# A change to a kernel

A Trainium2 kernel in raw Bass. Each change is traced through the code before it is run; then its result is given, and at the end why.

## The inputs

From the reference program:

~~~python
kernel_name = 'mk_adj_resnorm_d2_adj_r2_864c64'
~~~

The reference program's inputs, by name, type and shape:

~~~text
x: float32 [16, 512, 128]
adj: float32 [16, 512, 512]
L1_gnn_w_se: float32 [3, 128]
L1_gnn_b_se: float32 [3]
L1_gnn_conv1_w: float32 [128, 128, 1]
L1_gnn_bn1_g: float32 [128]
L1_gnn_bn1_b: float32 [128]
L1_gnn_bn1_m: float32 [128]
L1_gnn_bn1_v: float32 [128]
L1_gnn_conv2_w: float32 [128, 128, 17]
L1_gnn_bn2_g: float32 [128]
L1_gnn_bn2_b: float32 [128]
L1_gnn_bn2_m: float32 [128]
L1_gnn_bn2_v: float32 [128]
L1_gnn_w_msg: float32 [128, 128]
L1_gnn_b_msg: float32 [128]
L1_gnn_w_ih: float32 [384, 256]
L1_gnn_b_ih: float32 [384]
L1_gnn_w_hh: float32 [384, 128]
L1_gnn_b_hh: float32 [384]
~~~

## The kernel

This version passes the check below. Parts that the changes do not touch are left out, as marked.

~~~python
from contextlib import ExitStack
import numpy as np
import concourse.bass as bass
from concourse import mybir
F32 = mybir.dt.float32
F32R = mybir.dt.float32r
ALU = mybir.AluOpType
ACT = mybir.ActivationFunctionType
AX = mybir.AxisListType
B, N, D = 16, 512, 128
T = N // 128
SE = 3
TAPS = 17
PAD = TAPS // 2
HT = (TAPS + 1) // 2
HALF = N // 2
HW = HALF + PAD
EPS = 1e-5
MIN_NORM = 1e-15
MAX_NORM = 1.0 - 0.004
ARTANH_MAX = float(np.float32(1 - 1e-07))
SERIES_BELOW = 0.25
SERIES = [1.0 / (2 * k + 1) for k in range(8)]
(V_G1, V_B1, V_M1, V_V1, V_G2, V_B2, V_M2, V_V2, V_IR, V_IZ, V_IN, V_HR, V_HZ, V_HN, V_SE) = range(15)
N_VEC = 15
(C_MU, C_NU, C_AA, C_BA, C_CA, C_AB, C_BB, C_CB) = range(8)
(W_SC1, W_BI1, W_SC2, W_BI2, W_HR, W_HZ, W_N, W_HHN, W_NU, W_T1, W_T2, W_T3, W_T4) = range(13)
# ... lines 28 to 42 left out
def build(nc, x, adj_t, w_conv2, w_gru, w_small, vectors, b_msg, rows_const, ident_in, out):
    with ExitStack() as ctx:
        def sem(name):
            return ctx.enter_context(nc.semaphore(name))
        def sb(name, shape, dt=F32, where=ctx):
            return where.enter_context(nc.sbuf_tensor(name, shape, dt))
        def psum(name):
            return ctx.enter_context(nc.psum_tensor(name, [128, 512], F32))
        bank_a = [psum("bank_a0"), psum("bank_a1")]
        bank_c = psum("bank_c")
        bank_p = psum("bank_p")
        bank_x = psum("bank_x")
        bank_y = psum("bank_y")
# ... lines 56 to 58 left out
        adj_hi = sb("adj_hi", [128, T, N], F32R)
        adj_lo = sb("adj_lo", [128, T, N], F32R)
        conv_hi = sb("conv_hi", [128, 3, HT, 128], F32R)
        conv_lo = sb("conv_lo", [128, 3, HT, 128], F32R)
        gru_hi = sb("gru_hi", [128, 9, 128], F32R)
        gru_lo = sb("gru_lo", [128, 9, 128], F32R)
        small_hi = sb("small_hi", [128, 3, 128], F32R)
        small_lo = sb("small_lo", [128, 3, 128], F32R)
        ident = sb("ident", [128, 128])
        vec = sb("vec", [128, N_VEC])
# ... lines 69 to 75 stand in the diff
        xt = sb("xt", [128, T, 128])
        xt_hi = sb("xt_hi", [128, T, 128], F32R)
        xt_lo = sb("xt_lo", [128, T, 128], F32R)
        supp = sb("supp", [128, N])
        supp_sq = sb("supp_sq", [128, T, 128])
        ss = sb("ss", [128, T])
        norm0 = sb("norm0", [128, T])
# ... lines 83 to 86 left out
        y1 = sb("y1", [128, T, 128])
        st1 = sb("st1", [128, T, 6])
        mv1 = sb("mv1", [128, 3, T])
        ve1 = sb("ve1", [128, T])
# ... lines 91 to 94 left out
        x1t_lo = [sb(f"x1t_lo{i}", [128, N], F32R) for i in range(2)]
        h = sb("h", [128, 3, HW])
# ... lines 97 to 111 stand in the diff
        am_lo = sb("am_lo", [128, T, N], F32R)
        msg = sb("msg", [128, T, 128])
# ... lines 114 to 124 left out
        xc_hi = sb("xc_hi", [128, N], F32R)
        xc_lo = sb("xc_lo", [128, N], F32R)
# ... lines 127 to 135 left out
        y2 = sb("y2", [128, T, 128])
        st2 = sb("st2", [128, T, 6])
        mv2 = sb("mv2", [128, 3, T])
# ... lines 139 to 157 stand in the diff
        xr_dram = x.rearrange("b (t p) d -> b p t d", p=128)
        adj_dram = adj_t.rearrange("b (t p) i -> b p t i", p=128)
        out_dram = out.rearrange("b (t p) d -> b p t d", p=128)
        def row_of(dram, b):
            return dram[b] if isinstance(b, int) else dram[bass.ds(b, 1)].rearrange("a p t d -> (a p) t d")
        def cast_r(ap):
            return ap
# ... lines 165 to 199 stand in the diff
                store(n - 3, 0)
                load(n + 1, 0)
                store(n - 2, 1)
            load(B - 1, 1)
            for b in range(B - 4, B):
                store(b, b % 2)
            for par in range(2):
# ... lines 207 to 223 stand in the diff
                pool.tensor_tensor(xt[:], x_rows[par][:], a_all, ALU.mult).then_inc(S["xt_done"], 1)
                pool.tensor_tensor(xt_hi[:], x_rows[par][:], a_all, ALU.mult).then_inc(S["xt_hi_done"], 1)
                pool.wait_ge(S["xt_done"], n + 1)
                pool.wait_ge(S["xt_hi_done"], n + 1)
                pool.tensor_tensor(xt_lo[:], xt[:], xt_hi[:].bitcast(F32), ALU.subtract).then_inc(S["xt_lo_done"], 1)
            def adj_low(n, par):
                for t in range(T):
                    pool.wait_ge(S["adj_hi_done"], at(n, T, t + 1))
                    pool.tensor_tensor(adj_lo[:, t, :], adj_sb[par][:, t, :], adj_hi[:, t, :].bitcast(F32),
# ... lines 233 to 239 stand in the diff
                pool.wait_ge(S["nn_done"], t + 1)
                pool.tensor_tensor(xd[:], x1t[par][:], nn[:], ALU.subtract).then_inc(S["xd_done"], 1)
# ... lines 242 to 277 stand in the diff
                    act.wait_ge(S["supp_mm"], n)
                for t in range(T):
# ... lines 280 to 286 stand in the diff
                    act.activation(supp_sq[:, t, :], bank_x[:, t * 128:(t + 1) * 128], ACT.Square,
                                   accum_out=ss[:, t:t + 1]).then_inc(S["ss_done"], 1)
            def front_tanh(n):
                act.wait_ge(S["norm_done"], n + 1)
                act.activation(th[:], norm[:], ACT.Tanh).then_inc(S["th_done"], 1)
            def front_x1t(n, par):
                act.wait_ge(S["x1t_mm"], n + 1)
                act.activation(x1t_hi[par][:], bank_x[:], ACT.Copy)
                act.activation(x1t[par][:], bank_x[:], ACT.Copy).then_inc(S["x1t_out"], 1)
                act.activation(x1_bias[:], bank_x[:], ACT.Identity, bias=der[:, W_BI2:W_BI2 + 1]
                               ).then_inc(S["x1t_out"], 1)
# ... lines 298 to 329 left out
            def main_exp(b, t):
                act.wait_ge(S["dist_mm"], at(b, T, t + 1))
                act.activation(e[:, t, :], bank_a[t % 2][:], ACT.Exp, scale=2.0).then_inc(S["exp_done"], 1)
            def main_amhi(b, t):
                act.wait_ge(S["am_done"], at(b, T, t + 1))
                act.activation(am_hi[:, t, :], e[:, t, :], ACT.Copy).then_inc(S["amhi_done"], 1)
            def main_conv_hi(b):
                act.wait_ge(S["cv_done"], b + 1)
                act.activation(xc_hi[:], cv[:], ACT.Relu).then_inc(S["xc_hi_done"], 1)
# ... lines 339 to 386 stand in the diff
            def small(ins):
                steps[0] += 1
                ins.then_inc(S["small_step"], 1)
                dve.wait_ge(S["small_step"], steps[0])
            for buf in (h, h_hi, h_lo):
# ... lines 392 to 460 stand in the diff
                dve.wait_ge(S["norm_done"], n + 1)
                dve.reciprocal(rnorm[:], norm[:]).then_inc(S["rnorm_done"], 1)
                dve.wait_ge(S["rnorm_done"], n + 1)
                dve.wait_ge(S["th_done"], n + 1)
                dve.scalar_tensor_tensor(fac[:], th[:], MAX_NORM, rnorm[:], ALU.min, ALU.mult).then_inc(S["fac_done"], 1)
            def front_y1(n, par):
                dve.wait_ge(S["fac_done"], n + 1)
                for t in range(T):
                    dve.scalar_tensor_tensor(y1[:, t, :], bank_x[:, t * 128:(t + 1) * 128], fac[:, t:t + 1],
                                             x_rows[par][:, t, :], ALU.mult, ALU.add).then_inc(S["y1_done"], 1)
            def stats(y, st, mv, ve, b, y_sem, y_per, st_sem, mv_sem, ve_sem):
# ... lines 472 to 484 left out
            def front_x1(n, par):
                if not (isinstance(n, int) and n < 2):
                    dve.wait_ge(S["y2_done"], n - 1)
                dve.wait_ge(S["pow_v1"], n + 1)
                for t in range(T):
                    dve.tensor_scalar(x1_rows[par][:, t, :], y1[:, t, :], mv1[:, 0, t:t + 1], rstd1[:, t:t + 1],
                                      ALU.subtract, ALU.mult).then_inc(S["x1_done"], 1)
# ... lines 492 to 501 left out
                dve.tensor_tensor(un[:], bank_p[:], un[:], ALU.add).then_inc(S["npre_done"], 1)
            def tail_o(t):
                dve.wait_ge(S["xd_done"], t + 1)
                dve.wait_ge(S["tz_done"], t + 1)
                dve.scalar_tensor_tensor(xd[:], tz[:], 1.0, xd[:], ALU.add, ALU.mult).then_inc(S["gate_done"], 1)
                dve.wait_ge(S["gate_done"], t + 1)
                dve.scalar_tensor_tensor(o[:], xd[:], 0.5, nn[:], ALU.mult, ALU.add).then_inc(S["o_done"], 1)
            def tail_y2(t, par):
                dve.wait_ge(S["out_mm"], t + 1)
                dve.tensor_tensor(y2[:], bank_w[:].rearrange("p (t d) -> p t d", t=T), x1_rows[par][:], ALU.add
# ... lines 512 to 524 stand in the diff
                dve.wait_ge(S["hhi_done"], b + 1)
                dve.tensor_tensor(h_lo[:, 0:2, :], h[:, 0:2, :], h_hi[:, 0:2, :].bitcast(F32), ALU.subtract
                                  ).then_inc(S["hlo_done"], 1)
                dve.tensor_tensor(h[:, 2, :], h[:, 0, :], h[:, 1, :], ALU.add).then_inc(S["hsum_done"], 1)
# ... lines 529 to 531 left out
                dve.tensor_tensor(h_lo[:, 2, :], h[:, 2, :], h_hi[:, 2, :].bitcast(F32), ALU.subtract
                                  ).then_inc(S["slo_done"], 1)
            def main_q(b):
                dve.wait_ge(S["smix_done"], b + 1)
                dve.scalar_tensor_tensor(q[:], bank_y[:], vec[:, V_SE:V_SE + 1], s_mix[:], ALU.add, ALU.mult
                                         ).then_inc(S["q_done"], 1)
                dve.wait_ge(S["q_done"], b + 1)
                dve.tensor_copy(q_hi[:], q[:]).then_inc(S["qhi_done"], 1)
            def main_dab(b):
                dve.wait_ge(S["qhi_done"], b + 1)
                dve.wait_ge(S["tatb_done"], at(b, 2, 2))
                dve.scalar_tensor_tensor(da[:], q_hi[:].bitcast(F32), rows[:, C_CA:C_CA + 1], ta[:], ALU.mult, ALU.add
                                         ).then_inc(S["da_done"], 1)
# ... lines 545 to 550 stand in the diff
            def main_msglo(b):
                dve.wait_ge(S["msg_hi_done"], b + 1)
                dve.scalar_tensor_tensor(msg_lo[:], msg[:], 0.0, msg_hi[:].bitcast(F32), ALU.max, ALU.subtract
                                         ).then_inc(S["msglo_done"], 1)
            def main_am(b, par, t):
                dve.wait_ge(S["exp_done"], at(b, T, t + 1))
                dve.tensor_tensor(e[:, t, :], e[:, t, :], adj_sb[par][:, t, :], ALU.mult).then_inc(S["am_done"], 1)
            def main_amlo(b, t):
                dve.wait_ge(S["amhi_done"], at(b, T, t + 1))
                dve.tensor_tensor(am_lo[:, t, :], e[:, t, :], am_hi[:, t, :].bitcast(F32), ALU.subtract
                                  ).then_inc(S["amlo_done"], 1)
            def main_conv(b):
# ... lines 563 to 566 left out
                for g in range(2):
                    ins = dve.scalar_tensor_tensor(zv[:, g, :], bank_p[:, 0:HALF], der[:, W_SC2:W_SC2 + 1],
# ... lines 569 to 571 left out
                dve.scalar_tensor_tensor(cv[:].rearrange("p (m g) -> p g m", g=2),
                                         bank_c[:].rearrange("p (g m) -> p g m", g=2), der[:, W_SC2:W_SC2 + 1],
                                         zv, ALU.mult, ALU.add).then_inc(S["cv_done"], 1)
            def main_conv_lo(b):
                dve.wait_ge(S["xc_hi_done"], b + 1)
                dve.scalar_tensor_tensor(xc_lo[:], cv[:], 0.0, xc_hi[:].bitcast(F32), ALU.max, ALU.subtract
                                         ).then_inc(S["xc_lo_done"], 1)
# ... lines 579 to 585 stand in the diff
                main_h(b)
                main_q(b)
                main_msgv(b)
                main_dab(b)
# ... lines 590 to 637 stand in the diff
                pe.matmul(out_ap, w_hi, v_hi, start=start, stop=False)
                pe.matmul(out_ap, w_lo, v_hi, start=False, stop=False)
                return pe.matmul(out_ap, w_hi, v_lo, start=False, stop=stop)
            def front_support(n):
# ... lines 642 to 648 stand in the diff
                pe.wait_ge(S["supp_out"], n + 1)
                for t in range(T):
                    last = pe.transpose(bank_x[:, t * 128:(t + 1) * 128], supp[:, t * 128:(t + 1) * 128], ident[:])
                last.then_inc(S["srow_mm"], 1)
            def front_x1t(n, par):
                for t in range(T):
                    pe.wait_ge(S["x1_done"], at(n, T, t + 1))
                    last = pe.transpose(bank_x[:, t * 128:(t + 1) * 128], x1_rows[par][:, t, :], ident[:])
                last.then_inc(S["x1t_mm"], 1)
            def tail_rows(t):
                pe.wait_ge(S["o_done"], t + 1)
                for k in range(T):
                    last = pe.transpose(bank_w[:, k * 128:(k + 1) * 128], o[:, k * 128:(k + 1) * 128], ident[:])
                last.then_inc(S["out_mm"], 1)
            def conv_part(b, p, which):
# ... lines 664 to 667 left out
                for s in range(HT):
                    last = pe.matmul(out_ap, w[:, p, s, :], v[:, sig, s:s + HALF],
                                     start=which == 0 and s == 0, stop=which == 2 and s == HT - 1)
                return last
            def dist(b, t):
                pe.matmul(bank_a[t % 2][:], da[:, t * 128:(t + 1) * 128], db[:], start=True, stop=True
# ... lines 674 to 680 stand in the diff
                pe.wait_ge(S["x1t_lo_done"], b + 1)
                passes(bank_x[:], small_hi[:, 0, :], small_lo[:, 0, :], xh[:], xl[:]).then_inc(S["conv1_done"], 1)
# ... lines 683 to 689 stand in the diff
                    pe.wait_ge(S["msgv_done"], b)
                for k in range(T):
# ... lines 692 to 722 stand in the diff
                conv_part(b, 0, 1)
                conv_part(b, 0, 2).then_inc(S["conv2_done"], 1)
# ... lines 725 to 761 stand in the diff
    import concourse.bacc as _bacc
# ... lines 763 to 793 left out
~~~

## The check

Each version is built for the chip and then run in the instruction-level simulator with its race detector on. The run must end, and the outputs must be finite and agree with the reference within bounds. A version can fail by a data race, a semaphore race, a deadlock, NaN or inf, wrong values, a read of memory that it has not written, or a refusal by the build. The simulator fills memory that was never written with NaN and refuses most reads of bytes that still belong to an earlier tile.

## Change 1, to the kernel above

~~~diff
--- before.py
+++ after.py
@@ -69,7 +69,6 @@
         rows = sb("rows", [128, 8])
         der = sb("der", [128, 13])
         bmsg = sb("bmsg", [128, T, 128])
-        half_pow = sb("half_pow", [128, T])
         neg_half_pow = sb("neg_half_pow", [128, T])
         art = sb("art", [128, (B + 1) * T])
         x_rows = [sb(f"x_rows{i}", [128, T, 128]) for i in range(2)]
@@ -97,15 +96,18 @@
         h_hi = sb("h_hi", [128, 3, HW], F32R)
         h_lo = sb("h_lo", [128, 3, HW], F32R)
         x1_bias = sb("x1_bias", [128, N])
+        sm = [sb(f"sm{i}", [128, B * T]) for i in range(8)]
+        pow_half = sb("pow_half", [128, B * T])
+        nbias2 = sb("nbias2", [128, T])
         prep = ExitStack()
-        CH = 4
-        NB = B * T // CH
-        x_all = [sb(f"x_all{c}", [128, NB, 128], where=prep) for c in range(CH)]
+        EARLY = 2
+        CHUNKS = [(2, 6), (6, 11), (11, B)]
+        x_all = [sb(f"x_all{c}", [128, (b1 - b0) * T, 128], where=prep) for c, (b0, b1) in enumerate(CHUNKS)]
+        x_sq = [sb(f"x_sq{i}", [128, T, 128], where=prep) for i in range(EARLY)]
         w2_st = sb("w2_st", [128, TAPS, 128], where=prep)
         filt = sb("filt", [128, 2, HT, 128], where=prep)
         gru_st = sb("gru_st", [128, 9, 128], where=prep)
         small_st = sb("small_st", [128, 3, 128], where=prep)
-        sm = [sb(f"sm{i}", [128, B * T], where=prep) for i in range(8)]
         prep.close()
         e = sb("e", [128, T, N])
         am_hi = sb("am_hi", [128, T, N], F32R)
@@ -139,19 +141,19 @@
         ve2 = sb("ve2", [128, T])
         rstd2 = sb("rstd2", [128, T])
         y_out = [sb(f"y_out{i}", [128, T, 128]) for i in range(2)]
-        names = """prep_x0 prep_x1 prep_x2 prep_x3 prep_w2 prep_gru prep_small prep_vec adj_in0 adj_in1
+        names = """prep_x0 prep_x1 prep_x2 prep_rows prep_ident prep_bmsg prep_w2 prep_gru prep_small prep_vec adj_in0 adj_in1
             x_in0 x_in1 stored0 stored1
-            sq_done ssum_done small_step root_done ln_done ln_ready art_done pool_const pad_done
-            vec_step vec_eps vec_pow vec_done filt_done wsplit_hi wsplit_lo
+            sq_early sq_done ssum_early ssum_done ss_ready small_step root_done ln_done ln_ready art_done pool_const pad_done
+            vec_step vec_eps vec_pow vec_done filt_done filt_split conv_hi_done gru_hi_done small_lo_done conv_lo_done gru_lo_done
             xt_done xt_hi_done xt_lo_done adj_hi_done adj_lo_done pow_ns pow_v1 pow_v2 xd_done
             conv1_done se_done msg_mm ghn_mm conv_p1 conv2_done dist_mm supp_mm srow_mm out_mm nmp_mm
             r_mm z_mm n_mm x1t_mm
-            tr_done tz_done h_done smix_done nn_done msg_hi_done ghn_done tatb_done exp_done
+            tr_done tz_done h_done smix_done small_hi_done nn_done msg_hi_done ghn_done tatb_done exp_done
             supp_out ss_done th_done xc_hi_done nm_hi_done x1t_out
             un_done npre_done hhi_done hlo_done hsum_done shi_done slo_done q_done qhi_done da_done dadb_done
             msgv_done msglo_done gate_done o_done am_done amhi_done amlo_done norm_done rnorm_done fac_done
             y1_done st1_done mv1_done ve1_done x1_done cz_done cv_done xc_lo_done
-            y2_done st2_done mv2_done ve2_done out_done nm_lo_done x1t_lo_done""".split()
+            y2_done st2_done mv2_done ve2_done nb2_done out_done nm_lo_done x1t_lo_done""".split()
         S = {n: sem(n) for n in names}
         def at(b, per, k):
             return b * per + k
@@ -165,35 +167,34 @@
         block = ctx.enter_context(nc.Block())
         @block.sync
         def _(sp):
-            def load_x(b, par, turn):
+            def load_x(b, par):
                 sp.dma_start(x_rows[par][:], row_of(xr_dram, b)).then_inc(S[f"x_in{par}"], 16)
-            def load_adj(b, par, turn):
+            def load_adj(b, par):
                 sp.dma_start(adj_sb[par][:], row_of(adj_dram, b)).then_inc(S[f"adj_in{par}"], 16)
             def load(n, par):
                 sp.wait_ge(S["y1_done"], at(n - 2, T, T))
-                load_x(n, par, None)
+                load_x(n, par)
                 sp.wait_ge(S["am_done"], at(n - 2, T, T))
                 sp.wait_ge(S["adj_lo_done"], at(n - 2, T, T))
-                load_adj(n, par, None)
+                load_adj(n, par)
             def store(b, par):
                 sp.wait_ge(S["out_done"], at(b, T, T))
                 sp.dma_start(row_of(out_dram, b), y_out[par][:]).then_inc(S[f"stored{par}"], 16)
-            x_chunks = x.rearrange("(c b) (t p) d -> c p (b t) d", c=CH, p=128)
             sp.dma_start(vec[:], vectors).then_inc(S["prep_vec"], 16)
-            sp.dma_start(rows[:], rows_const).then_inc(S["prep_vec"], 16)
-            for c in range(CH):
-                sp.dma_start(x_all[c][:], x_chunks[c]).then_inc(S[f"prep_x{c}"], 16)
-                if c == 0:
-                    sp.dma_start(small_st[:], w_small).then_inc(S["prep_small"], 16)
-                    sp.dma_start(w2_st[:], w_conv2).then_inc(S["prep_w2"], 16)
-            sp.dma_start(ident[:], ident_in).then_inc(S["prep_vec"], 16)
+            sp.dma_start(rows[:], rows_const).then_inc(S["prep_rows"], 16)
+            load_x(0, 0)
+            load_x(1, 1)
+            load_adj(0, 0)
+            sp.dma_start(small_st[:], w_small).then_inc(S["prep_small"], 16)
+            sp.dma_start(w2_st[:], w_conv2).then_inc(S["prep_w2"], 16)
+            sp.dma_start(ident[:], ident_in).then_inc(S["prep_ident"], 16)
+            sp.dma_start(gru_st[:], w_gru).then_inc(S["prep_gru"], 16)
             sp.dma_start(bmsg[:], b_msg.rearrange("(a c d) -> a c d", a=1, c=1).to_broadcast([128, T, 128])
-                         ).then_inc(S["prep_vec"], 16)
-            load_x(0, 0, None)
-            load_adj(0, 0, None)
-            sp.dma_start(gru_st[:], w_gru).then_inc(S["prep_gru"], 16)
-            load_x(1, 1, None)
-            load_adj(1, 1, None)
+                         ).then_inc(S["prep_bmsg"], 16)
+            for c, (b0, b1) in enumerate(CHUNKS):
+                sp.dma_start(x_all[c][:], x[b0:b1].rearrange("b (t p) d -> p (b t) d", p=128)
+                             ).then_inc(S[f"prep_x{c}"], 16)
+            load_adj(1, 1)
             load(2, 0)
             with sp.Fori(3, B - 1, 2) as n:
                 load(n, 1)
@@ -207,17 +208,21 @@
                 sp.wait_ge(S[f"stored{par}"], 16 * (B // 2))
         @block.gpsimd
         def _(pool):
-            pool.memset(half_pow[:], 0.5).then_inc(S["pool_const"], 1)
+            pool.memset(pow_half[:], 0.5).then_inc(S["pool_const"], 1)
             pool.memset(neg_half_pow[:], -0.5).then_inc(S["pool_const"], 1)
             pool.wait_ge(S["pool_const"], 2)
             pool.wait_ge(S["vec_eps"], 2)
             pool.tensor_tensor(der[:, W_T3:W_T3 + 2], der[:, W_T1:W_T1 + 2], neg_half_pow[:, 0:2], ALU.pow
                                ).then_inc(S["vec_pow"], 1)
+            def roots(part, b0, b1):
+                pool.wait_ge(S["ss_ready"], part)
+                c = slice(b0 * T, b1 * T)
+                pool.tensor_tensor(sm[1][:, c], sm[0][:, c], pow_half[:, c], ALU.pow).then_inc(S["root_done"], 1)
             def xt_split(n, par, turn):
                 pool.wait_ge(S[f"x_in{par}"], turn)
-                if isinstance(n, int) and n == 0:
-                    pool.wait_ge(S["art_done"], 1)
-                else:
+                if isinstance(n, int):
+                    pool.wait_ge(S["art_done"], 1 if n < EARLY else 2)
+                if not (isinstance(n, int) and n == 0):
                     pool.wait_ge(S["supp_mm"], n)
                 a = art[:, n * T:(n + 1) * T] if isinstance(n, int) else art[:, bass.ds(n * T, T)]
                 a_all = a.unsqueeze(2).to_broadcast([128, T, 128])
@@ -233,7 +238,7 @@
                                        ALU.subtract).then_inc(S["adj_lo_done"], 1)
             def front_pows(n):
                 pool.wait_ge(S["ss_done"], at(n, T, T))
-                pool.tensor_tensor(norm0[:], ss[:], half_pow[:], ALU.pow).then_inc(S["pow_ns"], 1)
+                pool.tensor_tensor(norm0[:], ss[:], pow_half[:, 0:T], ALU.pow).then_inc(S["pow_ns"], 1)
                 pool.wait_ge(S["ve1_done"], n + 1)
                 pool.tensor_tensor(rstd1[:], ve1[:], neg_half_pow[:], ALU.pow).then_inc(S["pow_v1"], 1)
             def tail_xd(t, par):
@@ -242,36 +247,44 @@
             def tail_pow(t):
                 pool.wait_ge(S["ve2_done"], t + 1)
                 pool.tensor_tensor(rstd2[:], ve2[:], neg_half_pow[:], ALU.pow).then_inc(S["pow_v2"], 1)
-            def step(b, par, first=False, last=False, in_turn=None):
+            def step(b, par, first=False, front=True, ahead=None):
                 n, t = b + 1, b - 1
-                if not last:
-                    xt_split(n, 1 - par, in_turn)
                 if not first:
                     tail_xd(t, 1 - par)
-                if not last:
-                    adj_low(n, 1 - par)
+                if front:
                     front_pows(n)
+                if ahead is not None:
+                    xt_split(b + 2, par, ahead)
                 if not first:
                     tail_pow(t)
+                if ahead is not None:
+                    adj_low(b + 2, par)
+            roots(1, 0, EARLY)
+            adj_low(0, 0)
             xt_split(0, 0, 16)
-            adj_low(0, 0)
             front_pows(0)
-            step(0, 0, first=True, in_turn=16)
-            with pool.Fori(1, B - 1, 2) as b:
-                step(b, 1, in_turn=8 * b + 24)
-                step(b + 1, 0, in_turn=8 * b + 24)
-            step(B - 1, 1, last=True)
+            xt_split(1, 1, 16)
+            adj_low(1, 1)
+            roots(2, EARLY, B)
+            step(0, 0, first=True, ahead=32)
+            with pool.Fori(1, B - 3, 2) as b:
+                step(b, 1, ahead=8 * b + 24)
+                step(b + 1, 0, ahead=8 * b + 32)
+            step(B - 3, 1, ahead=16 * (B // 2))
+            step(B - 2, 0)
+            step(B - 1, 1, front=False)
             tail_xd(B - 1, 1)
             tail_pow(B - 1)
         @block.scalar
         def _(act):
-            for c in range(CH):
-                act.wait_ge(S[f"prep_x{c}"], 16)
-                act.activation(x_all[c][:], x_all[c][:], ACT.Square).then_inc(S["sq_done"], 1)
-            act.wait_ge(S["ssum_done"], CH + 1)
-            act.activation(sm[1][:], sm[0][:], ACT.Sqrt).then_inc(S["root_done"], 1)
-            act.wait_ge(S["ln_ready"], 1)
-            act.activation(sm[5][:], sm[4][:], ACT.Ln).then_inc(S["ln_done"], 1)
+            act.wait_ge(S["x_in0"], 16)
+            act.activation(x_sq[0][:], x_rows[0][:], ACT.Square).then_inc(S["sq_early"], 1)
+            act.wait_ge(S["x_in1"], 16)
+            act.activation(x_sq[1][:], x_rows[1][:], ACT.Square).then_inc(S["sq_early"], 1)
+            def logs(part, b0, b1):
+                act.wait_ge(S["ln_ready"], part)
+                c = slice(b0 * T, b1 * T)
+                act.activation(sm[5][:, c], sm[4][:, c], ACT.Ln).then_inc(S["ln_done"], 1)
             def adj_high(n, par, turn):
                 act.wait_ge(S[f"adj_in{par}"], turn)
                 if not (isinstance(n, int) and n == 0):
@@ -280,7 +293,7 @@
                     act.activation(adj_hi[:, t, :], adj_sb[par][:, t, :], ACT.Copy).then_inc(S["adj_hi_done"], 1)
             def front_support(n):
                 act.wait_ge(S["supp_mm"], n + 1)
-                act.activation(supp[:], bank_y[:], ACT.Copy).then_inc(S["supp_out"], 1)
+                act.activation(supp[:], bank_p[:], ACT.Copy).then_inc(S["supp_out"], 1)
             def front_squares(n):
                 act.wait_ge(S["srow_mm"], n + 1)
                 for t in range(T):
@@ -339,48 +352,79 @@
             def main_nm_hi(b):
                 act.wait_ge(S["nmp_mm"], b + 1)
                 act.activation(nm_hi[:], bank_y[:], ACT.Copy).then_inc(S["nm_hi_done"], 1)
-            def step(b, par, first=False, last=False, in_turn=None):
+            def tail_out(t, par, stored):
+                act.wait_ge(S["nb2_done"], t + 1)
+                if stored is not None:
+                    act.wait_ge(S[f"stored{par}"], stored)
+                for k in range(T):
+                    act.activation(y_out[par][:, k, :], y2[:, k, :], ACT.Identity, bias=nbias2[:, k:k + 1],
+                                   scale=rstd2[:, k:k + 1]).then_inc(S["out_done"], 1)
+            def step(b, par, first=False, front=True, ahead=None, stored=None):
                 n, t = b + 1, b - 1
                 if not first:
                     tail_rz(t)
                 main_h(b)
                 main_mix(b)
-                if not last:
-                    adj_high(n, 1 - par, in_turn)
                 if not first:
                     tail_n(t)
                 main_tab(b)
                 main_msg(b)
                 main_ghn(b)
+                if front:
+                    front_support(n)
                 main_exp(b, 0)
                 main_exp(b, 1)
-                if not last:
-                    front_support(n)
+                if front:
+                    front_squares(n)
+                main_amhi(b, 0)
+                main_amhi(b, 1)
                 main_exp(b, 2)
                 main_exp(b, 3)
-                if not last:
-                    front_squares(n)
-                for k in range(T):
-                    main_amhi(b, k)
-                if not last:
+                if front:
                     front_tanh(n)
+                main_amhi(b, 2)
+                main_amhi(b, 3)
+                if first:
+                    logs(2, EARLY, B)
                 main_conv_hi(b)
                 main_nm_hi(b)
-                if not last:
+                if front:
                     front_x1t(n, 1 - par)
+                if ahead is not None:
+                    adj_high(b + 2, par, ahead)
+                if not first:
+                    tail_out(t, 1 - par, stored)
+            logs(1, 0, EARLY)
             adj_high(0, 0, 16)
+            act.wait_ge(S["prep_small"], 16)
+            act.activation(small_hi[:], small_st[:], ACT.Copy).then_inc(S["small_hi_done"], 1)
+            act.wait_ge(S["filt_split"], 1)
+            act.activation(conv_hi[:, 1:3, :, :], filt[:], ACT.Copy).then_inc(S["conv_hi_done"], 1)
+            act.activation(conv_hi[:, 0, :, :], w2_st[:, 0:TAPS:2, :], ACT.Copy).then_inc(S["conv_hi_done"], 1)
+            act.wait_ge(S["prep_gru"], 16)
+            act.activation(gru_hi[:], gru_st[:], ACT.Copy).then_inc(S["gru_hi_done"], 1)
+            for c in range(len(CHUNKS)):
+                act.wait_ge(S[f"prep_x{c}"], 16)
+                act.activation(x_all[c][:], x_all[c][:], ACT.Square).then_inc(S["sq_done"], 1)
+                if c == 0:
+                    front_support(0)
+                    front_squares(0)
+                    front_tanh(0)
             act.wait_ge(S["vec_done"], 1)
-            front_support(0)
-            front_squares(0)
-            front_tanh(0)
             front_x1t(0, 0)
-            step(0, 0, first=True, in_turn=16)
-            with act.Fori(1, B - 1, 2) as b:
-                step(b, 1, in_turn=8 * b + 24)
-                step(b + 1, 0, in_turn=8 * b + 24)
-            step(B - 1, 1, last=True)
+            adj_high(1, 1, 16)
+            step(0, 0, first=True, ahead=32)
+            step(1, 1, ahead=32)
+            step(2, 0, ahead=48)
+            with act.Fori(3, B - 3, 2) as b:
+                step(b, 1, ahead=8 * b + 24, stored=8 * b - 8)
+                step(b + 1, 0, ahead=8 * b + 32, stored=8 * b - 8)
+            step(B - 3, 1, ahead=16 * (B // 2), stored=8 * (B - 3) - 8)
+            step(B - 2, 0, stored=8 * (B - 3) - 8)
+            step(B - 1, 1, front=False, stored=8 * (B - 1) - 8)
             tail_rz(B - 1)
             tail_n(B - 1)
+            tail_out(B - 1, 1, 8 * (B - 1) - 8)
         @block.vector
         def _(dve):
             steps = [0]
@@ -392,69 +436,70 @@
                 v = buf[:] if buf is h else buf[:].bitcast(F32)
                 dve.memset(v[:, :, 0:PAD // 2], 0.0)
                 dve.memset(v[:, :, PAD // 2 + HALF:HW], 0.0).then_inc(S["pad_done"], 1)
-            dve.wait_ge(S["prep_vec"], 64)
+            dve.wait_ge(S["prep_vec"], 16)
+            dve.wait_ge(S["prep_rows"], 16)
             dve.tensor_scalar(der[:, W_T1:W_T1 + 1], vec[:, V_V1:V_V1 + 1], EPS, None, ALU.add).then_inc(S["vec_eps"], 1)
             dve.tensor_scalar(der[:, W_T2:W_T2 + 1], vec[:, V_V2:V_V2 + 1], EPS, None, ALU.add).then_inc(S["vec_eps"], 1)
+            def roots_in(part, b0, b1):
+                c = slice(b0 * T, b1 * T)
+                dve.tensor_scalar(sm[0][:, c], sm[0][:, c], MIN_NORM * MIN_NORM, None, ALU.max
+                                  ).then_inc(S["ss_ready"], 1)
+            def log_in(part, b0, b1):
+                c = slice(b0 * T, b1 * T)
+                dve.wait_ge(S["root_done"], part)
+                small(dve.tensor_scalar(sm[2][:, c], sm[1][:, c], MIN_NORM, None, ALU.max))
+                small(dve.tensor_scalar(sm[3][:, c], sm[2][:, c], ARTANH_MAX, None, ALU.min))
+                small(dve.tensor_scalar(sm[6][:, c], sm[3][:, c], -1.0, 1.0, ALU.mult, ALU.add))
+                small(dve.reciprocal(sm[6][:, c], sm[6][:, c]))
+                dve.tensor_scalar(sm[7][:, c], sm[3][:, c], SERIES_BELOW, None, ALU.is_lt)
+                dve.scalar_tensor_tensor(sm[4][:, c], sm[3][:, c], 1.0, sm[6][:, c], ALU.add, ALU.mult
+                                         ).then_inc(S["ln_ready"], 1)
+                dve.wait_ge(S["ln_ready"], part)
+                small(dve.tensor_tensor(sm[3][:, c], sm[3][:, c], sm[3][:, c], ALU.mult))
+                small(dve.tensor_scalar(sm[6][:, c], sm[3][:, c], SERIES[-1], None, ALU.mult))
+                for k in SERIES[-2:0:-1]:
+                    small(dve.scalar_tensor_tensor(sm[6][:, c], sm[6][:, c], k, sm[3][:, c], ALU.add, ALU.mult))
+                small(dve.tensor_scalar(sm[6][:, c], sm[6][:, c], SERIES[0], None, ALU.add))
+                small(dve.reciprocal(sm[2][:, c], sm[2][:, c]))
+            def art_out(part, b0, b1):
+                c = slice(b0 * T, b1 * T)
+                dve.wait_ge(S["ln_done"], part)
+                small(dve.scalar_tensor_tensor(sm[5][:, c], sm[5][:, c], 0.5, sm[2][:, c], ALU.mult, ALU.mult))
+                small(dve.tensor_tensor(sm[6][:, c], sm[6][:, c], sm[5][:, c], ALU.subtract))
+                small(dve.tensor_tensor(sm[6][:, c], sm[6][:, c], sm[7][:, c], ALU.mult))
+                dve.tensor_tensor(art[:, c], sm[5][:, c], sm[6][:, c], ALU.add).then_inc(S["art_done"], 1)
+            for i in range(EARLY):
+                dve.wait_ge(S["sq_early"], i + 1)
+                dve.tensor_reduce(sm[0][:, i * T:(i + 1) * T], x_sq[i][:], AX.X, ALU.add).then_inc(S["ssum_early"], 1)
+            dve.wait_ge(S["ssum_early"], EARLY)
+            roots_in(1, 0, EARLY)
             small(dve.tensor_tensor(der[:, W_HR:W_HR + 2], vec[:, V_IR:V_IR + 2], vec[:, V_HR:V_HR + 2], ALU.add))
             small(dve.tensor_scalar(der[:, W_HR:W_HR + 2], der[:, W_HR:W_HR + 2], 0.5, None, ALU.mult))
             small(dve.tensor_scalar(der[:, W_HHN:W_HHN + 1], vec[:, V_HN:V_HN + 1], 0.5, None, ALU.mult))
             small(dve.tensor_tensor(der[:, W_NU:W_NU + 1], vec[:, V_SE:V_SE + 1], rows[:, C_MU:C_MU + 1], ALU.mult))
             small(dve.tensor_tensor(der[:, W_NU:W_NU + 1], der[:, W_NU:W_NU + 1], rows[:, C_NU:C_NU + 1], ALU.add))
+            log_in(1, 0, EARLY)
+            art_out(1, 0, EARLY)
             dve.wait_ge(S["vec_pow"], 1)
             for k, (g, bb, m, sc, bi) in enumerate(((V_G1, V_B1, V_M1, W_SC1, W_BI1), (V_G2, V_B2, V_M2, W_SC2, W_BI2))):
                 small(dve.tensor_tensor(der[:, sc:sc + 1], vec[:, g:g + 1], der[:, W_T3 + k:W_T3 + k + 1], ALU.mult))
                 small(dve.tensor_tensor(der[:, bi:bi + 1], vec[:, m:m + 1], der[:, sc:sc + 1], ALU.mult))
-                small(dve.tensor_tensor(der[:, bi:bi + 1], vec[:, bb:bb + 1], der[:, bi:bi + 1], ALU.subtract))
-            dve.engine_nop().then_inc(S["vec_done"], 1) if False else dve.tensor_copy(
-                der[:, W_N:W_N + 1], vec[:, V_IN:V_IN + 1]).then_inc(S["vec_done"], 1)
-            def sums(c):
-                dve.wait_ge(S["sq_done"], c + 1)
-                dve.tensor_reduce(sm[0][:, c * NB:(c + 1) * NB], x_all[c][:], AX.X, ALU.add).then_inc(S["ssum_done"], 1)
-            sums(0)
-            dve.wait_ge(S["prep_small"], 16)
-            small(dve.tensor_copy(small_hi[:], small_st[:]))
-            dve.tensor_tensor(small_lo[:], small_st[:], small_hi[:].bitcast(F32), ALU.subtract).then_inc(S["wsplit_lo"], 1)
-            sums(1)
+                ins = dve.tensor_tensor(der[:, bi:bi + 1], vec[:, bb:bb + 1], der[:, bi:bi + 1], ALU.subtract)
+            ins.then_inc(S["vec_done"], 1)
             dve.wait_ge(S["prep_w2"], 16)
             even = w2_st[:, 0:TAPS:2, :]
             odd = w2_st[:, 1:TAPS:2, :]
             dve.tensor_tensor(filt[:, 0, 0:HT - 1, :], odd, even[:, 0:HT - 1, :], ALU.subtract)
             dve.tensor_scalar(filt[:, 0, HT - 1, :], even[:, HT - 1, :], -1.0, None, ALU.mult)
             dve.tensor_tensor(filt[:, 1, 1:HT, :], odd, even[:, 1:HT, :], ALU.subtract)
-            small(dve.tensor_scalar(filt[:, 1, 0, :], even[:, 0, :], -1.0, None, ALU.mult))
-            dve.tensor_copy(conv_hi[:, 0, :, :], even)
-            small(dve.tensor_copy(conv_hi[:, 1:3, :, :], filt[:]))
-            sums(2)
-            dve.tensor_tensor(conv_lo[:, 0, :, :], even, conv_hi[:, 0, :, :].bitcast(F32), ALU.subtract)
-            dve.tensor_tensor(conv_lo[:, 1:3, :, :], filt[:], conv_hi[:, 1:3, :, :].bitcast(F32), ALU.subtract
-                              ).then_inc(S["wsplit_lo"], 1)
-            sums(3)
-            dve.wait_ge(S["ssum_done"], CH)
-            dve.tensor_scalar(sm[0][:], sm[0][:], MIN_NORM * MIN_NORM, None, ALU.max).then_inc(S["ssum_done"], 1)
-            dve.wait_ge(S["root_done"], 1)
-            small(dve.reciprocal(sm[2][:], sm[1][:]))
-            small(dve.tensor_tensor(sm[2][:], sm[0][:], sm[2][:], ALU.mult))
-            small(dve.tensor_tensor(sm[2][:], sm[1][:], sm[2][:], ALU.add))
-            small(dve.tensor_scalar(sm[2][:], sm[2][:], 0.5, MIN_NORM, ALU.mult, ALU.max))
-            small(dve.tensor_scalar(sm[3][:], sm[2][:], ARTANH_MAX, None, ALU.min))
-            small(dve.tensor_scalar(sm[6][:], sm[3][:], -1.0, 1.0, ALU.mult, ALU.add))
-            small(dve.reciprocal(sm[6][:], sm[6][:]))
-            small(dve.scalar_tensor_tensor(sm[4][:], sm[3][:], 1.0, sm[6][:], ALU.add, ALU.mult))
-            dve.tensor_scalar(sm[7][:], sm[3][:], SERIES_BELOW, None, ALU.is_lt).then_inc(S["ln_ready"], 1)
-            small(dve.tensor_tensor(sm[3][:], sm[3][:], sm[3][:], ALU.mult))
-            small(dve.tensor_scalar(sm[6][:], sm[3][:], SERIES[-1], None, ALU.mult))
-            for c in SERIES[-2:0:-1]:
-                small(dve.scalar_tensor_tensor(sm[6][:], sm[6][:], c, sm[3][:], ALU.add, ALU.mult))
-            small(dve.tensor_scalar(sm[6][:], sm[6][:], SERIES[0], None, ALU.add))
-            small(dve.reciprocal(sm[2][:], sm[2][:]))
-            dve.wait_ge(S["ln_done"], 1)
-            small(dve.scalar_tensor_tensor(sm[5][:], sm[5][:], 0.5, sm[2][:], ALU.mult, ALU.mult))
-            small(dve.tensor_tensor(sm[6][:], sm[6][:], sm[5][:], ALU.subtract))
-            small(dve.tensor_tensor(sm[6][:], sm[6][:], sm[7][:], ALU.mult))
-            dve.tensor_tensor(art[:, 0:B * T], sm[5][:], sm[6][:], ALU.add).then_inc(S["art_done"], 1)
-            dve.wait_ge(S["prep_gru"], 16)
-            small(dve.tensor_copy(gru_hi[:], gru_st[:]))
-            dve.tensor_tensor(gru_lo[:], gru_st[:], gru_hi[:].bitcast(F32), ALU.subtract).then_inc(S["wsplit_lo"], 1)
+            dve.tensor_scalar(filt[:, 1, 0, :], even[:, 0, :], -1.0, None, ALU.mult).then_inc(S["filt_split"], 1)
+            dve.wait_ge(S["small_hi_done"], 1)
+            dve.tensor_tensor(small_lo[:], small_st[:], small_hi[:].bitcast(F32), ALU.subtract).then_inc(S["small_lo_done"], 1)
+            dve.wait_ge(S["conv_hi_done"], 1)
+            dve.tensor_tensor(conv_lo[:, 1:3, :, :], filt[:], conv_hi[:, 1:3, :, :].bitcast(F32), ALU.subtract)
+            dve.wait_ge(S["conv_hi_done"], 2)
+            dve.tensor_tensor(conv_lo[:, 0, :, :], even, conv_hi[:, 0, :, :].bitcast(F32), ALU.subtract
+                              ).then_inc(S["conv_lo_done"], 1)
             def front_factor(n):
                 dve.wait_ge(S["pow_ns"], n + 1)
                 dve.tensor_scalar(norm[:], norm0[:], MIN_NORM, None, ALU.max).then_inc(S["norm_done"], 1)
@@ -512,13 +557,10 @@
                                   ).then_inc(S["y2_done"], 1)
             def tail_stats(t):
                 stats(y2, st2, mv2, ve2, t, "y2_done", 1, "st2_done", "mv2_done", "ve2_done")
-            def tail_out(t, par, stored):
+            def tail_bias(t):
                 dve.wait_ge(S["pow_v2"], t + 1)
-                if stored is not None:
-                    dve.wait_ge(S[f"stored{par}"], stored)
-                for k in range(T):
-                    dve.tensor_scalar(y_out[par][:, k, :], y2[:, k, :], mv2[:, 0, k:k + 1], rstd2[:, k:k + 1],
-                                      ALU.subtract, ALU.mult).then_inc(S["out_done"], 1)
+                dve.scalar_tensor_tensor(nbias2[:], mv2[:, 0, :], -1.0, rstd2[:], ALU.mult, ALU.mult
+                                         ).then_inc(S["nb2_done"], 1)
             def main_h(b):
                 dve.wait_ge(S["h_done"], b + 1)
                 dve.tensor_copy(h_hi[:, 0:2, :], h[:, 0:2, :]).then_inc(S["hhi_done"], 1)
@@ -545,6 +587,8 @@
                 dve.scalar_tensor_tensor(db[:], q_hi[:].bitcast(F32), rows[:, C_CB:C_CB + 1], tb[:], ALU.mult, ALU.add
                                          ).then_inc(S["dadb_done"], 1)
             def main_msgv(b):
+                if isinstance(b, int) and b == 0:
+                    dve.wait_ge(S["prep_bmsg"], 16)
                 dve.wait_ge(S["msg_mm"], b + 1)
                 dve.tensor_tensor(msg[:], bank_w[:].rearrange("p (t d) -> p t d", t=T), bmsg[:], ALU.add
                                   ).then_inc(S["msgv_done"], 1)
@@ -579,7 +623,7 @@
             def main_nm_lo(b):
                 dve.wait_ge(S["nm_hi_done"], b + 1)
                 dve.tensor_tensor(nm_lo[:], bank_y[:], nm_hi[:].bitcast(F32), ALU.subtract).then_inc(S["nm_lo_done"], 1)
-            def step(b, par, first=False, last=False, stored=None):
+            def step(b, par, first=False, front=True):
                 n, t = b + 1, b - 1
                 if not first:
                     tail_un(t)
@@ -590,48 +634,58 @@
                 if not first:
                     tail_o(t)
                 main_msglo(b)
-                for k in (0, 1):
-                    main_am(b, par, k)
-                for k in (0, 1):
-                    main_amlo(b, k)
-                for k in (2, 3):
-                    main_am(b, par, k)
-                for k in (2, 3):
-                    main_amlo(b, k)
-                if not last:
+                main_am(b, par, 0)
+                main_am(b, par, 1)
+                main_amlo(b, 0)
+                if front:
                     front_factor(n)
                     front_y1(n, 1 - par)
                     stats(y1, st1, mv1, ve1, n, "y1_done", T, "st1_done", "mv1_done", "ve1_done")
+                main_am(b, par, 2)
+                main_am(b, par, 3)
+                main_amlo(b, 1)
+                main_amlo(b, 2)
+                if front:
+                    front_x1(n, 1 - par)
+                main_amlo(b, 3)
+                if first:
+                    dve.wait_ge(S["ssum_done"], len(CHUNKS))
+                    art_out(2, EARLY, B)
                 main_conv(b)
                 if not first:
                     tail_y2(t, 1 - par)
-                if not last:
-                    front_x1(n, 1 - par)
                 main_conv_lo(b)
                 if not first:
                     tail_stats(t)
                 main_nm_lo(b)
-                if not last:
+                if front:
                     front_x1lo(n, 1 - par)
                 if not first:
-                    tail_out(t, 1 - par, stored)
-            front_factor(0)
-            front_y1(0, 0)
-            stats(y1, st1, mv1, ve1, 0, "y1_done", T, "st1_done", "mv1_done", "ve1_done")
-            front_x1(0, 0)
+                    tail_bias(t)
+            for c, (b0, b1) in enumerate(CHUNKS):
+                dve.wait_ge(S["sq_done"], c + 1)
+                dve.tensor_reduce(sm[0][:, b0 * T:b1 * T], x_all[c][:], AX.X, ALU.add).then_inc(S["ssum_done"], 1)
+                if c == 0:
+                    front_factor(0)
+                    front_y1(0, 0)
+                    stats(y1, st1, mv1, ve1, 0, "y1_done", T, "st1_done", "mv1_done", "ve1_done")
+                    front_x1(0, 0)
+            dve.wait_ge(S["ssum_done"], len(CHUNKS))
+            roots_in(2, EARLY, B)
             front_x1lo(0, 0)
+            dve.wait_ge(S["gru_hi_done"], 1)
+            dve.tensor_tensor(gru_lo[:], gru_st[:], gru_hi[:].bitcast(F32), ALU.subtract).then_inc(S["gru_lo_done"], 1)
+            log_in(2, EARLY, B)
             step(0, 0, first=True)
-            step(1, 1)
-            step(2, 0)
-            with dve.Fori(3, B - 1, 2) as b:
-                step(b, 1, stored=8 * b - 8)
-                step(b + 1, 0, stored=8 * b - 8)
-            step(B - 1, 1, last=True, stored=16 * ((B - 4) // 2 + 1))
+            with dve.Fori(1, B - 1, 2) as b:
+                step(b, 1)
+                step(b + 1, 0)
+            step(B - 1, 1, front=False)
             tail_un(B - 1)
             tail_o(B - 1)
             tail_y2(B - 1, 1)
             tail_stats(B - 1)
-            tail_out(B - 1, 1, 16 * ((B - 3) // 2 + 1))
+            tail_bias(B - 1)
         @block.tensor
         def _(pe):
             def passes(out_ap, w_hi, w_lo, v_hi, v_lo, start=True, stop=True):
@@ -642,7 +696,7 @@
                 pe.wait_ge(S["xt_lo_done"], n + 1)
                 for t in range(T):
                     pe.wait_ge(S["adj_lo_done"], at(n, T, t + 1))
-                    last = passes(bank_y[:], xt_hi[:, t, :], xt_lo[:, t, :], adj_hi[:, t, :], adj_lo[:, t, :],
+                    last = passes(bank_p[:], xt_hi[:, t, :], xt_lo[:, t, :], adj_hi[:, t, :], adj_lo[:, t, :],
                                   start=t == 0, stop=t == T - 1)
                 last.then_inc(S["supp_mm"], 1)
             def front_rows(n):
@@ -674,7 +728,7 @@
                           ).then_inc(S["dist_mm"], 1)
             def gate(out_ap, g, src, v_hi, v_lo, start, stop):
                 return passes(out_ap, gru_hi[:, 3 * src + g, :], gru_lo[:, 3 * src + g, :], v_hi, v_lo, start, stop)
-            def step(b, par, first=False, last=False):
+            def step(b, par, first=False, front=True):
                 n, t = b + 1, b - 1
                 xh, xl = x1t_hi[par], x1t_lo[par]
                 pe.wait_ge(S["x1t_out"], at(b, 2, 2))
@@ -683,7 +737,9 @@
                 if not first:
                     pe.wait_ge(S["nm_lo_done"], b)
                 passes(bank_y[:], small_hi[:, 1, :], small_lo[:, 1, :], xh[:], xl[:]).then_inc(S["se_done"], 1)
-                if not first:
+                if first:
+                    pe.wait_ge(S["gru_lo_done"], 1)
+                else:
                     pe.wait_ge(S["ghn_done"], b)
                 gate(bank_v[:], 2, 0, xh[:], xl[:], True, True).then_inc(S["ghn_mm"], 1)
                 if not first:
@@ -692,31 +748,31 @@
                     tile = slice(k * 128, (k + 1) * 128)
                     ins = passes(bank_w[:, tile], xh[:, tile], xl[:, tile], small_hi[:, 2, :], small_lo[:, 2, :])
                 ins.then_inc(S["msg_mm"], 1)
-                pe.wait_ge(S["hhi_done"], b + 1)
+                if front:
+                    if not first:
+                        pe.wait_ge(S["npre_done"], b)
+                    front_support(n)
+                pe.wait_ge(S["hlo_done"], b + 1)
                 conv_part(b, 1, 0)
                 conv_part(b, 1, 1)
-                pe.wait_ge(S["hlo_done"], b + 1)
+                pe.wait_ge(S["dadb_done"], b + 1)
+                if not first:
+                    pe.wait_ge(S["tr_done"], b)
+                dist(b, 0)
+                if not first:
+                    pe.wait_ge(S["tz_done"], b)
+                dist(b, 1)
+                if front:
+                    pe.wait_ge(S["h_done"], b + 1)
+                    front_rows(n)
                 conv_part(b, 1, 2)
                 conv_part(b, 2, 0)
-                pe.wait_ge(S["dadb_done"], b + 1)
-                if not first:
-                    pe.wait_ge(S["tr_done"], b)
-                dist(b, 0)
-                if not first:
-                    pe.wait_ge(S["tz_done"], b)
-                dist(b, 1)
-                pe.wait_ge(S["q_done"], b + 1)
-                if not last:
-                    front_support(n)
                 for k in (2, 3):
                     pe.wait_ge(S["exp_done"], at(b, T, k - 1))
                     dist(b, k)
                 conv_part(b, 2, 1)
-                if not last:
-                    pe.wait_ge(S["h_done"], b + 1)
-                    front_rows(n)
                 conv_part(b, 2, 2)
-                if not first:
+                if not front:
                     pe.wait_ge(S["npre_done"], b)
                 pe.wait_ge(S["slo_done"], b + 1)
                 conv_part(b, 0, 0)
@@ -725,37 +781,39 @@
                 if not first:
                     pe.wait_ge(S["msgv_done"], b + 1)
                     tail_rows(t)
+                pe.wait_ge(S["q_done"], b + 1)
                 pe.wait_ge(S["msglo_done"], b + 1)
                 for k in range(T):
                     pe.wait_ge(S["amlo_done"], at(b, T, k + 1))
                     ins = passes(bank_y[:], msg_hi[:, k, :], msg_lo[:, k, :], am_hi[:, k, :], am_lo[:, k, :],
                                  start=k == 0, stop=k == T - 1)
                 ins.then_inc(S["nmp_mm"], 1)
+                if front:
+                    front_x1t(n, 1 - par)
                 pe.wait_ge(S["exp_done"], at(b, T, 4))
                 gate(bank_a[0][:], 0, 0, xh[:], xl[:], True, False)
                 gate(bank_a[1][:], 1, 0, xh[:], xl[:], True, False)
                 pe.wait_ge(S["cv_done"], b + 1)
                 pe.wait_ge(S["xc_lo_done"], b + 1)
                 gate(bank_a[0][:], 0, 1, xc_hi[:], xc_lo[:], False, False)
-                if not last:
-                    front_x1t(n, 1 - par)
+                gate(bank_p[:], 2, 1, xc_hi[:], xc_lo[:], True, False)
                 gate(bank_a[1][:], 1, 1, xc_hi[:], xc_lo[:], False, False)
-                gate(bank_p[:], 2, 1, xc_hi[:], xc_lo[:], True, False)
                 pe.wait_ge(S["nm_lo_done"], b + 1)
                 gate(bank_a[0][:], 0, 2, nm_hi[:], nm_lo[:], False, True).then_inc(S["r_mm"], 1)
                 gate(bank_p[:], 2, 2, nm_hi[:], nm_lo[:], False, True).then_inc(S["n_mm"], 1)
                 gate(bank_a[1][:], 1, 2, nm_hi[:], nm_lo[:], False, True).then_inc(S["z_mm"], 1)
-            pe.wait_ge(S["prep_vec"], 64)
             front_support(0)
+            pe.wait_ge(S["prep_ident"], 16)
             front_rows(0)
             front_x1t(0, 0)
-            pe.wait_ge(S["wsplit_lo"], 3)
+            pe.wait_ge(S["small_lo_done"], 1)
+            pe.wait_ge(S["conv_lo_done"], 1)
             pe.wait_ge(S["pad_done"], 3)
             step(0, 0, first=True)
             with pe.Fori(1, B - 1, 2) as b:
                 step(b, 1)
                 step(b + 1, 0)
-            step(B - 1, 1, last=True)
+            step(B - 1, 1, front=False)
             tail_rows(B - 1)
 def kernel(**inputs):
     import numpy as _np
~~~

### Trace

1. The hunks in order.
   - Buffers: `half_pow` goes, `pow_half` [128, 64] and `nbias2` come, and `sm` leaves the `prep` stack. `x_all` becomes three chunks over batches 2..15, and `x_sq` is new.
   - Names: `prep_vec` splits, and `sq_early`, `nb2_done`, `filt_split` and similar are added.
   - SP: the load order changes, with chunk loads late.
   - Pool: `roots` computes the root, and `xt_split`/`adj_low` run two batches ahead.
   - ACT: early squares, `logs`, weight high parts, `tail_out`, and support read from `bank_p`.
   - DVE: `roots_in`, `log_in`, `art_out` and `tail_bias`. In `step`, `front_factor`/`front_y1`/`stats` and `front_x1` move earlier.
   - PE: support goes to `bank_p`, and `front_support`, `front_rows` and `front_x1t` move.

2. Early path: who writes `art` before `xt_split(0)`? ACT squares `x_rows[0]` and `x_rows[1]` after `x_in0`/`x_in1` reach 16. DVE reduces them into `sm[0]` columns 0..7 and waits `ssum_early` 2, then `roots_in(1, ...)` raises `ss_ready` to 1. Pool's `roots(1, 0, EARLY)` comes first in its body and raises `root_done`. DVE's `log_in(1)` raises `ln_ready`, ACT's `logs(1)` raises `ln_done`, and `art_out(1)` raises `art_done` to 1. Each wait has its producer ahead of it, and the ranges match.

3. Pool's constants: before `roots(1)`, `pool_const` is waited to 2 and `vec_eps` to 2. DVE raises the latter straight after `prep_vec` and `prep_rows`. The old 64 was a sum of four transfers on one semaphore; each now has its own semaphore and a wait of 16. `ident` is awaited on PE by `prep_ident`, and `bmsg` on DVE by `prep_bmsg` before `main_msgv(0)`. No moved read lacks its wait.

4. Memory under `prep`: can a later tile land on `x_all` or `gru_st` while it is read? `e` is written by `main_exp(0, 0)` after `dist_mm`, which follows `dadb_done` on DVE after all three reductions and the `gru_lo` subtraction. The places of the buffers in the omitted lines are not printed, so `main_mix(0)` against `gru_st` stays open: PE raises `se_done` before it waits `gru_lo_done`. The printed lines do not show whether those bytes overlap.

5. `bank_p`: support now shares it with the conv part and the n gate. PE waits `npre_done` >= b before `front_support(n)`, which covers the DVE read in `tail_un`. `front_rows(n)` waits `supp_out` n + 1 before `conv_part(b, 0, 0)`, so the ACT read is finished. The gate writes after `cv_done`. The Trainium skill's PSUM page says accesses by two engines to one bank and quadrant must not overlap, and these waits keep them apart.

6. Turn constants of the two-ahead loads. Batch n even needs 8n + 16 on `x_in0`, and n odd needs 8n + 8 on `x_in1`. Pool at b = 1: `ahead=8 * b + 24` is 32 for n = 3, correct. `ahead=8 * b + 32` is 40 for n = 4, where the third load ends at 48. The ACT loop at b = 3 gives 56 for n = 6, where 64 is needed. The Trainium skill's DMA page states that only the full 16 means all data landed, so 40 can pass with half of the engines finished on the chip. If the increment comes as one step of 16, only the 48 meets it. This is a fault in principle, first met in pool `step(2, ...)`.

7. Stored turns for `tail_out`: at b = 3, t = 2 rewrites `y_out[0]` and waits `stored0` 16, which is batch 0. The last `tail_out(15, 1, 112)` needs seven earlier odd stores, 112. These agree.

8. DVE step order against its own waits. `front_x1(n, par)` is unchanged and holds `dve.wait_ge(S["y2_done"], n - 1)` unless n is an integer below 2. `y2_done` is raised only by the single instruction in `tail_y2`, also on DVE, once per batch. In the old step, `tail_y2(t, 1 - par)` stood before `front_x1(n, 1 - par)`. In the new step, `front_x1` stands after `main_amlo(b, 2)`, while `tail_y2` stands after `main_conv(b)`. Can the wait be met?

9. First trips by hand. `front_x1(0, 0)` before the loop has n = 0, no wait. `step(0, 0, first=True)` calls `front_x1(1, 1)`, n = 1, no wait, and has no tail, so `y2_done` stays 0. Then `dve.Fori(1, B - 1, 2)` enters with b = 1: n = 2, t = 0, and n is a loop expression, so the guard does not skip. DVE waits for `y2_done` >= 1. The instruction that would make it 1 is `tail_y2(0, 0)`, later in the same step on the same queue. A queue held at its own wait never reaches it.

10. Could another engine release it? No printed line elsewhere increments `y2_done`; ACT only reads `y2` in `tail_out`. Is DVE sure to arrive at that wait? In step 1 it needs `exp_done` for tiles 2 and 3, `front_factor(2)` and `front_y1(2)`, which rest on support of batch 2, prepared in step 0. `adj_high(2)` on ACT waits `adj_in0` 32, whose load waits `am_done` 4 and `adj_lo_done` 4, both met in step 0. Nothing there needs the blocked tail. A middle trip, b = 7, would want `y2_done` 7 with 6 delivered: the same lack of one.

11. What stops after it: PE waits for `x1_done` in `front_x1t(2)`, ACT for `cv_done` in `main_conv_hi(1)`, and SP for `out_done` before `store(0, 0)`. All wait on DVE.

12. Weighing. The DVE self-wait in step 1 is certain on every schedule. The turn of 40 belongs to pool's `step(2)`, whose `tail_xd(1, ...)` needs `nn_done` for batch 1, which the stalled step never leads to, so it is not reached. The overlap in step 4 would come earlier, but rests on unseen places. The forecast is a deadlock, with DVE waiting for `y2_done` 1 before its own `tail_y2(0)`.

Verdict before the run: it deadlocks (chance of passing: 2 in 100).

### Result

The version deadlocked.

~~~text
DeadlockException: Deadlock detected!
simulate(): machine quiescent with 37 timeline(s) still parked — deadlock:
  core 0 I-1293: parked on SemWait { wait: SyncWait { sync_type: semaphore, id: 208, ant_name: Some("y2_done"), wait_mode: sem_ge_reg, wait_value: None, wait_reg: Some("DVE_DVE___fori_1177_i_snap_1180") }, receive_overhead_ns: 11 }
  core 0 I-2022: parked on SemWait { wait: SyncWait { sync_type: semaphore, id: 196, ant_name: Some("amlo_done"), wait_mode: sem_ge_reg, wait_value: None, wait_reg: Some("PE_tmp_2019") }, receive_overhead_ns: 29 }
  core 0 I-2477: parked on SemWait { wait: SyncWait { sync_type: semaphore, id: 213, ant_name: Some("out_done"), wait_mode: sem_ge_reg, wait_value: None, wait_reg: Some("SP_tmp_99") }, receive_overhead_ns: 0 }
  core 0 I-256: parked on SemWait { wait: SyncW
~~~

## Trying a fix

Steps 8 and 9 found it: I-1293 is DVE's `y2_done` wait (id 208) in `front_x1`; I-2022 and I-2477 are PE and SP waits; I-256 is cut. Moving `tail_y2` ahead preserves early `front_x1`. Step 6's short turns, pool's and ACT's `8 * b + 32`, become `8 * b + 40`.

~~~diff
--- before.py
+++ after.py
@@ -270,5 +270,5 @@
             with pool.Fori(1, B - 3, 2) as b:
                 step(b, 1, ahead=8 * b + 24)
-                step(b + 1, 0, ahead=8 * b + 32)
+                step(b + 1, 0, ahead=8 * b + 40)
             step(B - 3, 1, ahead=16 * (B // 2))
             step(B - 2, 0)
@@ -419,5 +419,5 @@
             with act.Fori(3, B - 3, 2) as b:
                 step(b, 1, ahead=8 * b + 24, stored=8 * b - 8)
-                step(b + 1, 0, ahead=8 * b + 32, stored=8 * b - 8)
+                step(b + 1, 0, ahead=8 * b + 40, stored=8 * b - 8)
             step(B - 3, 1, ahead=16 * (B // 2), stored=8 * (B - 3) - 8)
             step(B - 2, 0, stored=8 * (B - 3) - 8)
@@ -646,4 +646,6 @@
                 main_amlo(b, 1)
                 main_amlo(b, 2)
+                if not first:
+                    tail_y2(t, 1 - par)
                 if front:
                     front_x1(n, 1 - par)
@@ -653,6 +655,4 @@
                     art_out(2, EARLY, B)
                 main_conv(b)
-                if not first:
-                    tail_y2(t, 1 - par)
                 main_conv_lo(b)
                 if not first:
~~~

The wait for n - 1 now follows `tail_y2(n - 2)`. PE's `tail_rows` needs `o_done` and `msgv_done`, both raised earlier on DVE, and precedes PE's `amlo_done` waits, so no new cycle shows. ACT's previous read of `y2` precedes the `h_done` that DVE has awaited. Even turns become 48 for batch 4 and 64 for batch 6. The left-out conv and bias lines, and memory reused after `prep`, remain the main risk. Chance of passing: 77 in 100.

The patched version passed the check.

The run confirms that the patched version ends with correct outputs; it was not run on a chip. The patch cures the self-wait and keeps `front_x1` ahead of `main_conv`. In exchange, `main_amlo(b, 3)` now stands behind the `out_mm` wait of `tail_y2`. The two turn edits ran only together with the move, so neither is proven alone. That `h_done` follows ACT's `y2` read rests on a left-out `main_h`.

## Why change 1 failed

A wait at the head of an in-order queue is met only if its increment lies earlier on that queue or on another engine. In the passing kernel above, `tail_y2` stood before `front_x1` on DVE and kept this order. The code decides the case.

A chip would hang too: the wait sits ahead of its only producer in one instruction stream, and the Trainium skill's page on hangs lists an unsatisfiable semaphore wait as a cause.

The trace in hindsight. The forecast was right. Steps 8 and 9 decided it.

Step 11 is false in "PE waits for `x1_done` in `front_x1t(2)`": PE stops earlier, in the `nmp_mm` loop, at `amlo_done` 8 with 7 delivered, as the message's `amlo_done` entry fits.

Steps 4 and 5 rest partly on left-out lines: buffer places, and the bank each conv part writes. The patched version passed with both as they were.

Step 6's second fault recounts correctly: 40 where 48 is needed, 56 where 64 is. The deadlock comes before it, so the failing run did not test it, and no run tested the short turns without the deadlock. The patched version has 48 and 64.

Step 2 is false in saying that `roots(1, 0, EARLY)` comes first in pool's body: the two `memset` calls and the power into `der` stand ahead of it. The chain of step 2 does not turn on this, since DVE raises `vec_eps` before its early reductions.

To carry over. When a call is moved earlier within one engine's loop body, list each wait inside it and find the increment: if the only producer is a later call in the same body on the same engine, run the first trip whose guard no longer skips the wait.
